# One decoder layer: quantized grouped-query attention with RoPE, then a gated FFN

A Trainium2 kernel in raw Bass, and a series of changes to it. Each change is traced through the code, then its result is given.

The kernel runs 32 units, one for each pair of key/value group and batch, and each unit has four slots, one per query head. PE computes scores, attention, output tiles and the next unit's K, Q and V pieces; ACT takes exponentials and high halves, DVE takes some low halves and adds output tiles into `y`, Pool takes the others and does rope sums and powers, and SP moves data. Output tiles and pieces share the four `ps_p` banks as a ring of 22 entries per unit, numbered by `slot_sequence`. Before PE writes entry e, `bank_free(e)` waits on `o_add`, `piece_dve`, `y_read` or `m_xlo` until entry e − 4 has been consumed. The last unit uses `LAST`, which replaces the pieces by transposes for the normalisation ahead of the FFN, and the FFN then follows.

## The inputs

The reference program's inputs, by name, type and shape:

~~~text
L0_attn_hidden_states: float32 [4, 512, 512]
L0_attn_q_codes: int32 [512, 4096]
L0_attn_q_scales: float32 [4, 4096]
L0_attn_k_codes: int32 [512, 1024]
L0_attn_k_scales: float32 [4, 1024]
L0_attn_v_codes: int32 [512, 1024]
L0_attn_v_scales: float32 [4, 1024]
L0_attn_o_codes: int32 [4096, 512]
L0_attn_o_scales: float32 [32, 512]
L0_ffn_gate_w: int32 [1376, 512]
L0_ffn_gate_s: float32 [1376]
L0_ffn_up_w: int32 [1376, 512]
L0_ffn_up_s: float32 [1376]
L0_ffn_down_w: int32 [512, 1376]
L0_ffn_down_s: float32 [512]
~~~

## The kernel

This version passes the check below. Parts that the changes do not touch are left out, as marked.

~~~python
import math
from contextlib import ExitStack
import concourse.bass as bass
from concourse import mybir
F32 = mybir.dt.float32
F16 = mybir.dt.float16
I32 = mybir.dt.int32
BF16 = mybir.dt.bfloat16
ALU = mybir.AluOpType
ACT = mybir.ActivationFunctionType
AX = mybir.AxisListType.X
P = 128
NB, S, D = 4, 512, 512
NH, NKV, HD = 32, 8, 128
GS = 128
HG = NH // NKV
KT = D // P
TT = S // P
NT = NB * TT
UNITS = NKV * NB
QW, KW = HG * HD, HD
GW = QW + 2 * KW
DFF = 1376
FT = -(-DFF // P)
FLAST = DFF - (FT - 1) * P
CHUNKS = GW // P
CROWS = NKV * CHUNKS
EXACT = 0
TINY = 1e-30
EPS = 1e-5
X_UP = 16.0
W_UP = 1024.0
P_UP = 4096.0
O_UP = 16.0
H_DOWN = 1.0 / 16.0
QK_UP = 16.0
SCORE_SCALE = float(HD) ** -0.5 / (QK_UP * QK_UP)
MASKED = 2.0 ** 30
NO_MINIMUM = 3.0e38
EXP_UP = math.log(P_UP)
GROUPS = ((3,), (2,), (1, 0))
ORDER = (3, 2, 1, 0)
NG = len(GROUPS)
DONE = (1, 2, 4)
S_AT = {3: (0, 0), 2: (1, 0), 1: (2, 0), 0: (2, 256)}
P_AT = {3: 0, 2: 512, 1: 896, 0: 1152}
PW = 1280
BLOCKS = PW // P
RING = 4
FULL = (("K", "Q0"), ("Q1",), ("Q2", "V"), ("Q3",))
LAST = (("Y0",), ("Y1",), ("Y2", "X0"), ("Y3", "X1"))
START = ("K", "Q0", "Q1", "Q2", "V", "Q3")
ROPED = tuple(piece for piece in START if piece != "V")
def slot_sequence(pieces):
    return ("O0", "O1", "O2") + pieces + ("O3",)
def sequence(slots):
    return tuple(x for pieces in slots for x in slot_sequence(pieces))
ENTRIES = len(sequence(FULL))
def place(slots, h, name):
    return sum(len(slot_sequence(p)) for p in slots[:h]) + slot_sequence(slots[h]).index(name)
def bank_of(U_parity, e):
    return (ENTRIES * U_parity + e) % RING
def pieces_before(U):
    return len(START) * (U + 1)
def outs_before(U):
    return HG * KT * U - 3 * KT
def made(U, r, h, slots):
    return [(U + 1, 1 - r, piece, bank_of(r, place(slots, h, piece)), pieces_before(U) + START.index(piece) + 1)
            for piece in slots[h] if piece[0] in "KVQ"]
def made_before(U, r, h, slots):
    return made(U, r, h - 1, slots) if h else made(U - 1, 1 - r, HG - 1, FULL)
def made_two_before(U, r, h, slots):
    return made(U, r, h - 2, slots) if h > 1 else made(U - 1, 1 - r, HG - 2 + h, FULL)
def rope_index(V, piece):
    return len(ROPED) * V + ROPED.index(piece)
ROPE_BUF = {"K": 0, "Q0": 1, "Q1": 2, "Q2": 0, "Q3": 2}
BUF_USERS = {buf: tuple(piece for piece in ROPED if ROPE_BUF[piece] == buf) for buf in range(3)}
def swaps_landed(V, piece):
    users = BUF_USERS[ROPE_BUF[piece]]
    return 32 * (len(users) * V + users.index(piece) + 1)
def buffer_before(V, piece):
    users = BUF_USERS[ROPE_BUF[piece]]
    at = users.index(piece)
    return rope_index(V, users[at - 1]) + 1 if at else rope_index(V - 1, users[-1]) + 1
def after(eng, sem, value):
    if isinstance(value, int) and value <= 0:
        return
    eng.wait_ge(sem, value)
def flat(ap):
    return ap.rearrange("p a w -> p (a w)")
def layer(nc, x, w_codes, w_scales, o_codes, o_scales,
          gate_t, gate_s, up_t, up_s, down_t, down_s, cos_t, sin_t, ident_in, mask_in,
          head_scales, keep_in, scratch, out):
    ctx = ExitStack()
    with ctx:
        def sem(name):
            return ctx.enter_context(nc.semaphore(name))
        def psum(name, shape):
            return ctx.enter_context(nc.psum_tensor(name, shape, F32))
        def sb(name, shape, dt, where=ctx):
            return where.enter_context(nc.sbuf_tensor(name, shape, dt))
        ps_s = psum("ps_s", [P, 3, 512])
        ps_o = psum("ps_o", [P, 512])
        ps_p = psum("ps_p", [P, RING, 512])
        gu_bank = [ps_s[:, 0, :], ps_s[:, 1, :], ps_s[:, 2, :], ps_o[:, :]]
        row_bank = [ps_p[:, 2, :], ps_p[:, 3, :], ps_o[:, :]]
        turn_bank = [ps_p[:, 2, :], ps_p[:, 3, :]]
        y = sb("y", [P, NB, KT, S], F32)
        x_hi = sb("x_hi", [P, KT, NB * S], F16)
# ... lines 110 to 253 left out
        def rows_of(t):
            return y[:, t // TT, :, (t % TT) * P:(t % TT + 1) * P]
        def w_product(n):
            return prob[:, n % 2, 0:GW] if isinstance(n, int) and n < KT else w_scale[:, n % 2, :]
        block = ctx.enter_context(nc.Block())
        @block.sync
        def _(sp):
            def load_x(b):
                sp.dma_start(xs[:, b * TT:(b + 1) * TT, :],
                             x[b].rearrange("(t p) d -> p t d", p=P)).then_inc(x_in[b], 16)
            def load_code(n, buf):
                G, k = (n >> 2) & (NKV - 1), n & (KT - 1)
                sp.dma_start(w_code[:, buf, :],
                             w_codes[bass.ds(G, 1), bass.ds(k * P, P), :].rearrange("a p w -> p (a w)")
                             ).then_inc(w_in[buf], 16)
            def load_scale(n, buf):
                G, k = (n >> 2) & (NKV - 1), n & (KT - 1)
                sp.dma_start(w_scale[:, buf, :],
                             scratch[bass.ds(k, 1), bass.ds(G, 1), :].rearrange("k a w -> (k a) w").to_broadcast([P, GW])
                             ).then_inc(w_in[buf], 16)
# ... lines 274 to 281 left out
            def load_o(m):
                after(sp, o_cent, m)
                sp.sem_inc(sp_passed)
                H = m & (NH - 1)
                sp.dma_start(o_code[:, :], o_codes[bass.ds(H * P, P), :]).then_inc(o_in, 16)
            def swap_halves(V, vpar, piece):
                buf = ROPE_BUF[piece]
                after(sp, rot_sum, buffer_before(V, piece))
# ... lines 290 to 300 left out
            def turn_p_lo(n, hp):
                sp.wait_ge(p_lod, n + 1)
                sp.sem_inc(sp_passed)
                sp.dma_start_transpose(pt_lo[:, hp, :, :], p_lo[:, :]).then_inc(pt_lo_in, 16)
# ... lines 305 to 342 left out
            def load_res(t):
                after(sp, m_res, t - 1)
                sp.dma_start(xres[:, t % 2, :], x[t // TT, (t % TT) * P:(t % TT + 1) * P, :]).then_inc(res_in[t % 2], 16)
            def unit(U, r, slots=FULL, first=False, more=True, last=False):
                for h in range(HG):
                    n = U * HG + h
                    if first and h == 0:
                        swap_halves(0, 0, "Q3")
                    else:
                        for V, vpar, piece, bank, taken in made_before(U, r, h, slots):
                            if piece != "V":
                                swap_halves(V, vpar, piece)
                    turn_p_hi(n, h % 2)
                    turn_p_lo(n, h % 2)
                    if not (first and h < 2):
                        turn_o(n - 2, h % 2)
                    if first:
                        load_o(h + 1)
                    elif h == 0 and not last:
                        load_o(U + HG)
                    if h == 3 and more:
                        load_w(U + 6, r)
                    if last:
                        if h == 0:
                            sp.wait_ge(rot_sum, len(ROPED) * UNITS)
                        load_res(h)
# ... lines 369 to 388 left out
        def _(pool):
# ... lines 390 to 392 left out
            def rstd_batch(b):
                pool.wait_ge(ln_ve, b + 1)
                pool.tensor_tensor(rstd[:, :], ve[:, :], minus_half[:, :], ALU.pow).then_inc(ln_rstd, 1)
            def rope_add(V, vpar, piece, taken):
                buf = ROPE_BUF[piece]
                pool.wait_ge(piece_dve, taken)
                pool.sem_inc(pool_passed)
                pool.wait_ge(swap_in[buf], swaps_landed(V, piece))
                pool.sem_inc(pool_passed)
                pool.tensor_tensor(rot[:, buf, :], rot[:, buf, :], swap[:, buf, :], ALU.add).then_inc(rot_sum, 1)
            def rope_low(V, vpar, piece):
                buf = ROPE_BUF[piece]
                hi, lo = (k_hi[:, vpar, :], k_lo[:, vpar, :]) if piece == "K" else \
# ... lines 406 to 429 left out
            def start_rope(piece):
                rope_add(0, 0, piece, START.index(piece) + 1)
# ... lines 432 to 445 left out
            def power(q):
                pool.wait_ge(m_ve, q + 1)
                pool.tensor_tensor(rstd[:, q % 4:q % 4 + 1], ve[:, q % 4:q % 4 + 1], minus_half[:, 0:1],
                                   ALU.pow).then_inc(m_rstd, 1)
            def unit(U, r, slots, last=False, first=False):
                for h in range(HG):
                    n = U * HG + h
                    p_low(n, h % 2)
                    if first and h < 2:
                        if h == 1:
                            rope_low(0, 0, "Q3")
                    else:
                        o_low(n - 2)
                        for V, vpar, piece, bank, taken in made_two_before(U, r, h, slots):
                            if piece != "V":
                                rope_low(V, vpar, piece)
                    if first and h == 0:
                        start_rope("Q3")
                    else:
                        for V, vpar, piece, bank, taken in made_before(U, r, h, slots):
                            if piece != "V":
                                rope_add(V, vpar, piece, taken)
                    if h == 1 and not last:
                        dequant(U + 5, 1 - r)
                    if last and h:
                        power(2 * h - 1)
                    if last:
                        power(2 * h)
# ... lines 474 to 494 left out
        def _(act):
            def w_high(n, up=1.0):
                act.wait_ge(w_prod, n + 1)
                act.activation(flat(w_hi[:, bass.ds(n & (2 * KT - 1), 1), :]), w_product(n), ACT.Copy,
                               scale=up).then_inc(w_hid, 1)
            def o_centre(m):
                act.wait_ge(o_in, 16 * (m + 1))
                act.activation(flat(wo[:, bass.ds(m & (2 * HG - 1), 1), :]), o_code[:, :], ACT.Copy,
                               bias=-8.0).then_inc(o_cent, 1)
            def xt_high(b):
                for t in range(b * TT, (b + 1) * TT):
                    act.wait_ge(xt_ps, t + 1)
                    act.activation(x_hi[:, :, t * P:(t + 1) * P],
                                   row_bank[t % 3].rearrange("p (k c) -> p k c", k=KT),
                                   ACT.Copy, scale=X_UP).then_inc(xt_hi, 1)
            def rope_high(V, vpar, piece):
                buf = ROPE_BUF[piece]
                if piece == "K":
                    dst = k_hi[:, vpar, :]
                    after(act, s_ps, (V - 1) * HG * NG)
                else:
                    dst = q_hi[:, int(piece[1]), :]
                    after(act, s_ps, ((V - 1) * HG + int(piece[1]) + 1) * NG)
                act.wait_ge(rot_sum, rope_index(V, piece) + 1)
                act.activation(dst, rot[:, buf, :], ACT.Copy).then_inc(rot_hi, 1)
            def v_high(V, vpar, bank, taken):
                act.wait_ge(piece_ps, taken)
                after(act, oq_ps, (V - 1) * HG)
                act.activation(v_hi[:, vpar, :], ps_p[:, bank, :], ACT.Copy,
                               scale=O_UP / (X_UP * W_UP)).then_inc(v_hid, 1)
            def exps(n, hp, g):
                first, count = min(GROUPS[g]), len(GROUPS[g])
                act.wait_ge(low_done, n * TT + DONE[g])
                act.activation(exp_bias[:, hp, first:first + count], low[:, hp, first:first + count], ACT.Copy,
                               bias=EXP_UP).then_inc(bias_done, 1)
                act.wait_ge(bias_done, n * NG + g + 1)
                for i in GROUPS[g]:
                    a, w = P_AT[i], (i + 1) * P
# ... lines 533 to 535 left out
            def p_high(n, hp):
                after(act, pt_hi_in, 16 * n)
                after(act, p_lod, n)
                act.wait_ge(exp_done, (n + 1) * TT)
                act.activation(p_hi[:, :], prob[:, hp, :], ACT.Copy).then_inc(p_hid, 1)
# ... lines 541 to 550 left out
            def rows_out(t, bank):
                act.wait_ge(y_ps, t + 1)
                act.activation(rows_of(t), bank.rearrange("p (k c) -> p k c", k=KT), ACT.Copy).then_inc(y_read, 1)
            def xn_high(t, bank):
                act.wait_ge(m_xt, t + 1)
                act.activation(x_hi[:, :, t * P:(t + 1) * P], bank.rearrange("p (k c) -> p k c", k=KT),
                               ACT.Copy, scale=X_UP).then_inc(m_xhi, 1)
# ... lines 558 to 568 left out
            o_centre(0)
            v_high(0, 0, START.index("V") % 2, START.index("V") + 1)
            rope_high(0, 0, "Q1")
            xt_high(3)
            rope_high(0, 0, "Q2")
            w_high(4, W_UP)
            for g in range(NG):
                exps(0, 0, g)
            p_high(0, 0)
            def ffn_scales():
                act.wait_ge(sc_in, 32)
                act.mul(gate_f[:, :], gate_f[:, :], 1.0 / X_UP).then_inc(sc_cv, 1)
                act.mul(up_f[:, :], up_f[:, :], H_DOWN / X_UP).then_inc(sc_cv, 1)
            def unit(U, r, slots, last=False, first=False):
                for h in range(HG):
                    n = U * HG + h
                    if first and h:
                        o_centre(h)
                    if not (first and h < 2):
                        o_norm(n - 2, (h - 2) % HG)
                    if h == 3 and not last:
                        after(act, o_ps, outs_before(U) + 4)
                        o_centre(U + HG)
                    if h == 2 and not last:
                        act.wait_ge(piece_ps, pieces_before(U))
                        w_high(U + 5)
                    more = not (last and h == HG - 1)
                    if more:
                        exps(n + 1, (h + 1) % 2, 0)
                        exps(n + 1, (h + 1) % 2, 1)
                        exps(n + 1, (h + 1) % 2, 2)
                        p_high(n + 1, (h + 1) % 2)
                    if first and h == 0:
                        rope_high(0, 0, "Q3")
                    else:
                        for V, vpar, piece, bank, taken in made_before(U, r, h, slots):
                            if piece != "V":
                                rope_high(V, vpar, piece)
                    for V, vpar, piece, bank, taken in made(U, r, h, slots):
                        if piece == "V":
                            v_high(V, vpar, bank, taken)
                    for piece in slots[h]:
                        if piece[0] in "XY":
                            (xn_high if piece[0] == "X" else rows_out)(
                                int(piece[1]), ps_p[:, bank_of(r, place(slots, h, piece)), :])
            unit(0, 0, FULL, first=True)
            unit(1, 1, FULL)
# ... lines 616 to 621 left out
            o_norm(UNITS * HG - 1, HG - 1)
            xn_high(TT - 2, ps_p[:, 0, :])
            xn_high(TT - 1, ps_p[:, 1, :])
            act.wait_ge(sc_in, 48)
            act.mul(down_f[:, :], down_f[:, :], 1.0 / H_DOWN).then_inc(sc_cv, 1)
# ... lines 627 to 649 left out
        def _(pe):
# ... lines 651 to 658 left out
            def by_half(weights):
                return weights.rearrange("p (g k) w -> p g k w", g=2)
            def project(V, batch, piece, bank):
                a = QW if piece == "K" else int(piece[1]) * HD
                half = (V >> 2) & 1
                x0 = batch * S
                for k in range(KT):
                    if isinstance(V, int) and V == 0:
                        pe.wait_ge(w_hid if k == EXACT else w_lod, k + 1)
                    wh, wl = (flat(by_half(part)[:, bass.ds(half, 1), k, a:a + HD]) for part in (w_hi, w_lo))
                    xh, xl = x_hi[:, k, x0:x0 + S], x_lo[:, k, x0:x0 + S]
                    pe.matmul(ps_p[:, bank, :], wh, xh, start=(k == 0), stop=False)
                    mm = pe.matmul(ps_p[:, bank, :], wh, xl, start=False, stop=False)
                    if k != EXACT:
                        mm = pe.matmul(ps_p[:, bank, :], wl, xh, start=False, stop=(k == KT - 1))
                mm.then_inc(piece_ps, 1)
            def project_v(V, batch, bank):
                half = (V >> 2) & 1
                x0 = batch * S
                a = QW + KW
                for k in range(KT):
                    wh, wl = (flat(by_half(part)[:, bass.ds(half, 1), k, a:a + HD]) for part in (w_hi, w_lo))
                    for i in range(TT):
                        o = ps_p[:, bank, i * HD:(i + 1) * HD]
                        xh, xl = (part[:, k, x0 + i * P:x0 + (i + 1) * P] for part in (x_hi, x_lo))
                        pe.matmul(o, xh, wh, start=(k == 0 and i == 0), stop=False)
                        pe.matmul(o, xh, wl, start=False, stop=False)
                        mm = pe.matmul(o, xl, wh, start=False, stop=(k == KT - 1 and i == TT - 1))
                mm.then_inc(piece_ps, 1)
            def output(U, h, hp, nt, bank):
                w = flat(by_half(wo)[:, bass.ds((U >> 2) & 1, 1), h, nt * P:(nt + 1) * P])
                pe.matmul(ps_p[:, bank, :], w, flat(ot[:, hp, 0:TT, :]), start=True, stop=False)
                pe.matmul(ps_p[:, bank, :], w, flat(ot[:, hp, TT:2 * TT, :]), start=False, stop=True).then_inc(o_ps, 1)
            def scores(n, U, upar, h, g):
                if g == 0:
                    pe.wait_ge(rot_lo, rope_index(U, f"Q{h}") + 1)
                    after(pe, low_done, n * TT)
                for i in GROUPS[g]:
                    bank, col = S_AT[i]
                    w = (i + 1) * P
                    o = ps_s[:, bank, col:col + w]
                    qh, ql = q_hi[:, h, i * P:(i + 1) * P], q_lo[:, h, i * P:(i + 1) * P]
                    pe.matmul(o, qh, k_hi[:, upar, 0:w], start=True, stop=False)
                    pe.matmul(o, qh, k_lo[:, upar, 0:w], start=False, stop=False)
                    mm = pe.matmul(o, ql, k_hi[:, upar, 0:w], start=False, stop=True)
                mm.then_inc(s_ps, 1)
            def attend(n, upar, hp, v_taken):
                after(pe, oq_norm, n * TT)
                pe.wait_ge(pt_hi_in, 16 * (n + 1))
                pe.wait_ge(pt_lo_in, 16 * (n + 1))
                pe.wait_ge(piece_dve, v_taken)
                for i in ORDER:
                    o = ps_o[:, i * P:(i + 1) * P]
                    for j in range(i + 1):
                        vh, vl = v_hi[:, upar, j * HD:(j + 1) * HD], v_lo[:, upar, j * HD:(j + 1) * HD]
                        ph, pl = (part[:, hp, P_AT[i] // P + j, :] for part in (pt_hi, pt_lo))
                        pe.matmul(o, ph, vh, start=(i == ORDER[0] and j == 0), stop=False)
                        pe.matmul(o, ph, vl, start=False, stop=False)
                        mm = pe.matmul(o, pl, vh, start=False, stop=(i == ORDER[-1]))
                mm.then_inc(oq_ps, 1)
            def turn_y(t, bank):
                for k in range(KT):
                    mm = pe.transpose(bank[:, k * P:(k + 1) * P],
                                      y[:, t // TT, k, (t % TT) * P:(t % TT + 1) * P], ident[:, :])
                mm.then_inc(y_ps, 1)
            def turn_xn(t, bank):
                pe.wait_ge(m_xn, t + 1)
                for k in range(KT):
                    mm = pe.transpose(bank[:, k * P:(k + 1) * P], xn[:, t % 2, k * P:(k + 1) * P], ident[:, :])
                mm.then_inc(m_xt, 1)
            def start_piece(j):
                after(pe, piece_dve, j - 1)
                if j == 0:
                    pe.wait_ge(xt_lo, TT)
                (project_v(0, 0, j % 2) if START[j] == "V" else project(0, 0, START[j], j % 2))
            xt(0)
            start_piece(0)
# ... lines 736 to 740 left out
            start_piece(4)
            for g in range(NG):
                scores(0, 0, 0, 0, g)
            xt(3)
            start_piece(5)
            def unit(U, b, slots, last=False, first=False):
                r = b % 2
                names = sequence(slots)
                idle = place(slots, 3, "O0") if first else 0
                def bank_free(e):
                    if first and e < RING + idle:
                        skipped = [x for x, name in enumerate(names[:idle]) if name[0] == "O"]
                        used = [x for x in range(e) if x not in skipped and bank_of(r, x) == bank_of(r, e)]
                        pe.wait_ge(piece_dve, len(START) + sum(q[0] in "KVQ" for q in names[:used[-1] + 1]) if used
                                   else len(START))
                        return
                    back = e - RING
                    ahead = names[back] if back >= 0 else sequence(FULL)[back]
                    if back < 0:
                        tail = sequence(FULL)[back + 1:] if back < -1 else ()
                        outs = outs_before(U) - sum(q[0] == "O" for q in tail)
                        pieces = pieces_before(U) - sum(q[0] in "KVQ" for q in tail)
                    else:
                        outs = outs_before(U) + sum(q[0] == "O" for q in names[:back + 1])
                        pieces = pieces_before(U) + sum(q[0] in "KVQ" for q in names[:back + 1])
                    if ahead[0] == "O":
                        after(pe, o_add, outs)
                    elif ahead[0] == "Y":
                        pe.wait_ge(y_read, int(ahead[1]) + 1)
                    elif ahead[0] == "X":
                        pe.wait_ge(m_xlo, int(ahead[1]) + 1)
                    else:
                        pe.wait_ge(piece_dve, pieces)
                def out_tile(n, h, nt):
                    if first and h < 3:
                        return
                    e = place(slots, h, f"O{nt}")
                    bank_free(e)
                    if nt == 0:
                        pe.wait_ge(ot_in, 16 * (n - 2))
                    if h < 3:
                        output(U - 1, h + 1, (h + 1) % 2, nt, bank_of(r, e))
                    else:
                        if first:
                            pe.wait_ge(o_cent, 1)
                        elif b == 0 and nt == 0:
                            pe.wait_ge(o_cent, U + HG)
                        output(U, 0, 0, nt, bank_of(r, e))
                for h in range(HG):
                    n = U * HG + h
                    more = not (last and h == HG - 1)
                    nxt = (n + 1, U, r, h + 1) if h < HG - 1 else (n + 1, U + 1, (r + 1) % 2, 0)
                    if h > 1:
                        attend(n - 2, r, h % 2, pieces_before(U - 1) + START.index("V") + 1)
                    elif not first:
                        attend(n - 2, 1 - r, h % 2, pieces_before(U - 2) + START.index("V") + 1)
                    if more:
                        scores(*nxt, 0)
                    out_tile(n, h, 0)
                    if more:
                        scores(*nxt, 1)
                    out_tile(n, h, 1)
                    if more:
                        scores(*nxt, 2)
                    out_tile(n, h, 2)
                    for piece in slots[h]:
                        e = place(slots, h, piece)
                        if first and h == 0:
                            pe.wait_ge(xt_lo, NT)
                        bank_free(e)
                        bank = ps_p[:, bank_of(r, e), :]
                        if piece[0] == "Y":
                            turn_y(int(piece[1]), bank)
                        elif piece[0] == "X":
                            turn_xn(int(piece[1]), bank)
                        else:
                            if b == NB - 1 and piece == START[0]:
                                pe.wait_ge(w_lod, U + 5)
                            if piece == "V":
                                project_v(U + 1, (b + 1) % NB, bank_of(r, e))
                            else:
                                project(U + 1, (b + 1) % NB, piece, bank_of(r, e))
                    out_tile(n, h, 3)
            unit(0, 0, FULL, first=True)
            unit(1, 1, FULL)
            for U in range(2, UNITS - 1):
                unit(U, U % NB, FULL)
            unit(UNITS - 1, NB - 1, LAST, last=True)
            outs = outs_before(UNITS) + 3 * KT
            def last_output(h, nt, bank):
                if nt == 0:
                    pe.wait_ge(ot_in, 16 * ((UNITS - 1) * HG + h + 1))
                output(UNITS - 1, h, h % 2, nt, bank)
            attend(UNITS * HG - 2, (UNITS - 1) % 2, 0, 0)
            pe.wait_ge(m_xlo, 2)
            pe.wait_ge(y_read, TT)
            pe.wait_ge(o_add, outs - 3 * KT)
            for nt in range(KT):
                last_output(1, nt, nt)
            attend(UNITS * HG - 1, (UNITS - 1) % 2, 1, 0)
            pe.wait_ge(o_add, outs - 3 * KT + 1)
            turn_xn(TT - 2, ps_p[:, 0, :])
            pe.wait_ge(o_add, outs - 3 * KT + 2)
            turn_xn(TT - 1, ps_p[:, 1, :])
            for nt in range(KT):
                pe.wait_ge(o_add, outs - 2 * KT)
                if nt == 2:
                    pe.wait_ge(m_xlo, TT)
                last_output(2, nt, (nt + 2) % RING)
            for nt in range(KT):
                pe.wait_ge(o_add, outs - 2 * KT + nt + 1)
                last_output(3, nt, (nt + 2) % RING)
            pe.wait_ge(oq_norm, UNITS * HG * TT)
            pe.wait_ge(ffn_in, 2 * KT * 16)
            for c in range(NB):
                for f in range(FT):
                    j = c * FT + f
                    rows = P if f < FT - 1 else FLAST
                    if f == 0:
                        pe.wait_ge(m_xlo, (c + 1) * TT)
                    if c + 1 < NB and f in (0, 2, 4, 6):
                        t = (c + 1) * TT + f // 2
                        pe.wait_ge(y_read, t)
                        if t == TT:
                            pe.wait_ge(o_add, outs)
                        turn_y(t, turn_bank[0])
                    if c + 1 < NB and f in (4, 6, 8, 10):
                        t = (c + 1) * TT + (f - 4) // 2
                        pe.wait_ge(m_xlo, t)
                        turn_xn(t, turn_bank[1])
                    after(pe, silu_done, j - 1)
                    after(pe, hid_done, j - 1)
# ... lines 873 to 879 left out
                for i in range(TT):
# ... lines 881 to 884 left out
                    for f in range(FT):
                        rows = P if f < FT - 1 else FLAST
                        w = down_w[0:rows, f, :]
                        if i == 0:
                            pe.wait_ge(h_lod, c * FT + f + 1)
                        pe.matmul(ps_p[:, t % 2, :], h_hi[0:rows, f, i * P:(i + 1) * P], w, start=(f == 0), stop=False)
                        mm = pe.matmul(ps_p[:, t % 2, :], h_lo[0:rows, f, i * P:(i + 1) * P], w,
                                       start=False, stop=(f == FT - 1))
                    mm.then_inc(d_ps, 1)
        @block.vector
        def _(dve):
            def w_low(n, up=1.0, exact=False):
                dve.wait_ge(w_hid, n + 1)
                at = bass.ds(n & (2 * KT - 1), 1)
                a = QW + KW if exact else 0
                dve.scalar_tensor_tensor(flat(w_lo[:, at, a:GW]), w_product(n)[:, a:GW], up, flat(w_hi[:, at, a:GW]),
                                         ALU.mult, ALU.subtract).then_inc(w_lod, 1)
# ... lines 902 to 927 left out
            def dequant(n, buf):
                dve.wait_ge(w_in[buf], 32 * ((n >> 1) + 1))
                if isinstance(n, int) and n < KT:
                    after(dve, w_lod, n - 1)
                dve.sem_inc(dve_passed)
# ... lines 933 to 955 left out
            def take(V, vpar, piece, bank, taken):
                if piece == "V":
                    dve.wait_ge(v_hid, V + 1)
                    dve.sem_inc(dve_passed)
                    dve.scalar_tensor_tensor(v_lo[:, vpar, :], ps_p[:, bank, :], O_UP / (X_UP * W_UP),
                                             v_hi[:, vpar, :], ALU.mult, ALU.subtract).then_inc(piece_dve, 1)
                else:
                    buf = ROPE_BUF[piece]
                    dve.wait_ge(piece_ps, taken)
                    dve.sem_inc(dve_passed)
                    after(dve, swap_in[buf], swaps_landed(V, piece) - 32)
                    dve.sem_inc(dve_passed)
                    G = (V >> 2) & (NKV - 1)
                    f = factor[:, bass.ds(NH + G if piece == "K" else G * HG + int(piece[1]), 1)]
                    dve.scalar_tensor_tensor(other[:, buf, :], ps_p[:, bank, :], f, sin[:, :],
                                             ALU.mult, ALU.mult).then_inc(other_done, 1)
                    after(dve, rot_lo, buffer_before(V, piece))
                    dve.sem_inc(dve_passed)
                    dve.scalar_tensor_tensor(rot[:, buf, :], ps_p[:, bank, :], f, cos[:, :],
                                             ALU.mult, ALU.mult).then_inc(piece_dve, 1)
            def start_piece(j):
                if j == 0:
                    dve.wait_ge(table_in, 64)
                take(0, 0, START[j], j % 2, j + 1)
            def add_output(U, b, h, nt, bank, n):
                dve.wait_ge(o_ps, n + 1)
                tile = y[:, b, nt, :]
                scale = wo_scale[:, bass.ds(((U >> 2) & (NKV - 1)) * HG + h, 1), nt]
                dve.scalar_tensor_tensor(tile, ps_p[:, bank, :], scale, tile, ALU.mult, ALU.add).then_inc(o_add, 1)
            def lows(n, hp, g):
                if g == 0:
                    after(dve, p_lod, n - 1)
                    dve.sem_inc(dve_passed)
                dve.wait_ge(s_ps, n * NG + g + 1)
                dve.sem_inc(dve_passed)
                for i in GROUPS[g]:
                    bank, col = S_AT[i]
                    w = (i + 1) * P
                    dve.tensor_tensor_reduce(prob[:, hp, P_AT[i]:P_AT[i] + w], ps_s[:, bank, col:col + w],
                                             mask[:, S - w:], -SCORE_SCALE, NO_MINIMUM, ALU.add, ALU.min,
                                             accum_out=low[:, hp, i:i + 1]).then_inc(low_done, 1)
            def invert(n, h):
                dve.wait_ge(exp_done, (n + 1) * TT)
                dve.reciprocal(inv_sum[:, h, :], exp_sum[:, h % 2, :]).then_inc(inv_done, 1)
# ... lines 1000 to 1028 left out
            dve.wait_ge(mask_set, 1)
            for g in range(NG):
                lows(0, 0, g)
            start_piece(5)
# ... lines 1033 to 1035 left out
            def link(ins):
                step[0] += 1
                ins.then_inc(m_step, 1)
                dve.wait_ge(m_step, step[0])
            def statistics(source):
                q = asked[0] % 4
                asked[0] += 1
                link(dve.bn_stats(stats[:, q, :], source))
                link(dve.bn_aggr(mv[:, q, :], stats[:, q, :]))
                dve.tensor_scalar(ve[:, q:q + 1], mv[:, q, 1:2], EPS, None, ALU.add).then_inc(m_ve, 1)
            def newest():
                dve.wait_ge(m_rstd, asked[0])
                return (asked[0] - 1) % 4
            def rows_first(t):
                dve.wait_ge(y_read, t + 1)
                statistics(rows_of(t))
            def rows_add(t):
                q = newest()
                link(dve.tensor_scalar(rows_of(t), rows_of(t), mv[:, q, 0:1], rstd[:, q:q + 1],
                                       ALU.subtract, ALU.mult))
                dve.wait_ge(res_in[t % 2], 16 * (t // 2 + 1))
                dve.tensor_tensor(rows_of(t), rows_of(t), xres[:, t % 2, :].rearrange("p (k c) -> p k c", k=KT),
                                  ALU.add).then_inc(m_res, 1)
                dve.wait_ge(m_res, t + 1)
                statistics(rows_of(t))
            def to_xn(t):
                q = newest()
                if t == 0:
                    dve.wait_ge(rot_lo, len(ROPED) * UNITS)
                after(dve, m_xt, t - 1)
                dve.tensor_scalar(xn[:, t % 2, :].rearrange("p (k c) -> p k c", k=KT), rows_of(t), mv[:, q, 0:1],
                                  rstd[:, q:q + 1], ALU.subtract, ALU.mult).then_inc(m_xn, 1)
            def xn_low(t, bank):
                dve.wait_ge(m_xhi, t + 1)
                dve.scalar_tensor_tensor(x_lo[:, :, t * P:(t + 1) * P], bank.rearrange("p (k c) -> p k c", k=KT), X_UP,
                                         x_hi[:, :, t * P:(t + 1) * P], ALU.mult, ALU.subtract).then_inc(m_xlo, 1)
            def add_last(h, nt, bank):
                add_output(UNITS - 1, NB - 1, h, nt, bank, outs_before(UNITS) + (h - 1) * KT + nt)
            def unit(U, b, slots, last=False, first=False):
                r = b % 2
                def out_tile(h, nt):
                    bank = bank_of(r, place(slots, h, f"O{nt}"))
                    before = outs_before(U) + h * KT + nt
                    if h > 2:
                        add_output(U, b, 0, nt, bank, before)
                    elif not first:
                        add_output(U - 1, (b - 1) % NB, h + 1, nt, bank, before)
                for h in range(HG):
                    n = U * HG + h
                    hp = (h + 1) % 2
                    more = not (last and h == HG - 1)
                    for g in range(NG):
                        if more:
                            lows(n + 1, hp, g)
                        out_tile(h, g)
                    invert(n, h)
                    if last and h:
                        rows_add(h - 1)
                    for piece in slots[h]:
                        if piece[0] == "X":
                            xn_low(int(piece[1]), ps_p[:, bank_of(r, place(slots, h, piece)), :])
                    for V, vpar, piece, bank, taken in made(U, r, h, slots):
                        if piece != "V":
                            take(V, vpar, piece, bank, taken)
                    out_tile(h, 3)
                    for V, vpar, piece, bank, taken in made(U, r, h, slots):
                        if piece == "V":
                            take(V, vpar, piece, bank, taken)
                    if h == 3 and not last:
                        w_low(U + 5, exact=(b + 5) % KT == EXACT)
                    if last and h:
                        to_xn(h - 1)
                    if last:
                        rows_first(h)
            unit(0, 0, FULL, first=True)
            unit(1, 1, FULL)
            for U in range(2, UNITS - 1):
                unit(U, U % NB, FULL)
            unit(UNITS - 1, NB - 1, LAST, last=True)
            def hidden_low(c, f):
                j = c * FT + f
                rows = P if f < FT - 1 else FLAST
                dve.wait_ge(h_hid, j + 1)
                dve.tensor_tensor(h_lo[0:rows, f, :], hid[0:rows, j % 2, :], h_hi[0:rows, f, :],
                                  ALU.subtract).then_inc(h_lod, 1)
            rows_add(TT - 1)
            for nt in range(KT):
                add_last(1, nt, nt)
            to_xn(TT - 1)
            xn_low(TT - 2, ps_p[:, 0, :])
            xn_low(TT - 1, ps_p[:, 1, :])
            for h in (2, 3):
                for nt in range(KT):
                    add_last(h, nt, (nt + 2) % RING)
            dve.wait_ge(sc_cv, 4)
            def finish(t):
                i = t % TT
                q = newest()
                link(dve.tensor_scalar(z[:, i, :], z[:, i, :], mv[:, q, 0:1], rstd[:, q:q + 1],
                                       ALU.subtract, ALU.mult))
                zi = z[:, i, :].rearrange("p (k c) -> p k c", k=KT)
                dve.tensor_tensor(zi, zi, rows_of(t), ALU.add).then_inc(out_rdy, 1)
            for c in range(NB):
                for f in range(FT):
                    j = c * FT + f
                    rows = P if f < FT - 1 else FLAST
                    if c + 1 < NB and f in (4, 6, 8, 10):
                        xn_low((c + 1) * TT + (f - 4) // 2, turn_bank[1])
                    dve.wait_ge(silu_done, j + 1)
                    dve.wait_ge(u_ps, j + 1)
                    after(dve, h_lod, j - 1)
                    dve.scalar_tensor_tensor(hid[0:rows, j % 2, :], gu_bank[2 * (j % 2) + 1][0:rows, :],
                                             up_f[0:rows, f:f + 1], silu[0:rows, j % 2, :],
# ... lines 1149 to 1160 left out
                for i in range(TT):
                    t = c * TT + i
                    dve.wait_ge(d_ps, t + 1)
                    after(dve, out_dma[i], 16 * c)
                    dve.tensor_tensor(z[:, i, :], ps_p[:, t % 2, :], down_f[:, :], ALU.mult).then_inc(z_done, 1)
                    dve.wait_ge(z_done, t + 1)
                    statistics(z[:, i, :])
                    finish(t)
def rope_tables():
# ... lines 1170 to 1174 left out
    cos, sin = np.cos(angle).T * up, np.sin(angle).T * up
    return np.concatenate([cos, cos]).astype(f32), np.concatenate([sin, -sin]).astype(f32)
def halves(a):
    import numpy as np
    r, c = a.shape
    return np.ascontiguousarray(a.reshape(r, c // HD, HD // 2, 2).transpose(0, 1, 3, 2).reshape(r, c))
def by_group(*arrays):
    import numpy as np
    return np.concatenate([a.reshape(a.shape[0], NKV, -1).transpose(1, 0, 2) for a in arrays], axis=2)
def by_head(a):
    return a.reshape(-1, HD).T
def by_partition(scales):
    import numpy as np
    return np.pad(scales, (0, FT * P - DFF)).reshape(FT, P).T
def kernel(**inputs):
    import numpy as np
# ... lines 1191 to 1194 left out
    arrays = {
# ... lines 1196 to 1206 left out
        "keep_in": np.tile((np.arange(CHUNKS) < (QW + KW) // P).astype(np.float32), NKV)[:, None],
# ... lines 1208 to 1210 left out
    args = [nc.dram_tensor(k, v.shape, mybir.dt.from_np(v.dtype), kind="ExternalInput").ap() for k, v in arrays.items()]
    out = nc.dram_tensor("out", (NB, S, D), F32, kind="ExternalOutput").ap()
    scratch = nc.dram_tensor("scratch", (KT, NKV, GW), F32, kind="Internal").ap()
    layer(nc, *args, scratch, out)
    return run_bass_kernel_spmd(nc, [arrays], core_ids=[0]).results[0]["out"]
~~~

## The check

Each version is built for the chip and then run in the instruction-level simulator with its race detector on. The run must end, and the outputs must be finite and agree with the reference within bounds. A version can fail by a data race (a PSUM bank conflict among them), a semaphore race, a deadlock, NaN or inf, wrong values, a read of memory that it has not written, or a refusal by the build. The simulator fills memory that was never written with NaN and refuses most reads of bytes that still belong to an earlier tile.

## Change 1, to the kernel above

~~~diff
--- before.py
+++ after.py
@@ -52,7 +52,7 @@
 START = ("K", "Q0", "Q1", "Q2", "V", "Q3")
 ROPED = tuple(piece for piece in START if piece != "V")
 def slot_sequence(pieces):
-    return ("O0", "O1", "O2") + pieces + ("O3",)
+    return pieces[:1] + ("O0", "O1", "O2") + pieces[1:] + ("O3",)
 def sequence(slots):
     return tuple(x for pieces in slots for x in slot_sequence(pieces))
 ENTRIES = len(sequence(FULL))
@@ -1084,23 +1084,22 @@
                     n = U * HG + h
                     hp = (h + 1) % 2
                     more = not (last and h == HG - 1)
-                    for g in range(NG):
-                        if more:
+                    if more:
+                        for g in range(NG):
                             lows(n + 1, hp, g)
-                        out_tile(h, g)
                     invert(n, h)
                     if last and h:
                         rows_add(h - 1)
-                    for piece in slots[h]:
-                        if piece[0] == "X":
-                            xn_low(int(piece[1]), ps_p[:, bank_of(r, place(slots, h, piece)), :])
-                    for V, vpar, piece, bank, taken in made(U, r, h, slots):
-                        if piece != "V":
-                            take(V, vpar, piece, bank, taken)
-                    out_tile(h, 3)
-                    for V, vpar, piece, bank, taken in made(U, r, h, slots):
-                        if piece == "V":
-                            take(V, vpar, piece, bank, taken)
+                    taken_now = {item[2]: item for item in made(U, r, h, slots)}
+                    for entry in slot_sequence(slots[h]):
+                        if entry[0] == "O":
+                            out_tile(h, int(entry[1]))
+                        elif entry[0] == "X":
+                            xn_low(int(entry[1]), ps_p[:, bank_of(r, place(slots, h, entry)), :])
+                        elif entry in taken_now and entry != "V":
+                            take(*taken_now[entry])
+                    if "V" in taken_now:
+                        take(*taken_now["V"])
                     if h == 3 and not last:
                         w_low(U + 5, exact=(b + 5) % KT == EXACT)
                     if last and h:
~~~

The change puts the first piece of each slot ahead of O0 in the ring order and makes DVE consume entries in that order with V last, while PE keeps its issue order. Two things are to be checked: whether every wait in `bank_free` names a consumption DVE can reach from work PE has already issued, and whether `idle` in the first unit still yields correct `piece_dve` and `o_add` counts.

Ring entries are now K 0, O0–O2 1–3, Q0 4, O3 5, Q1 6, O0–O2 7–9, O3 10, Q2 11, O0–O2 12–14, V 15, O3 16, Q3 17, O0–O2 18–20, O3 21. PE still issues O0, O1, O2, the pieces, O3. K, Q1, Q2 and Q3 wait for 18 of the unit before, 2, 7 and 13, and O0–O2 also wait only on earlier slots, so PE reaches each first piece without DVE touching this slot's outputs. Q0 and V wait for K and Q2; the O3 entries wait for O0, Q1, O0 and Q3, all issued already. V, taken after O3, is first awaited at 19, one slot later. In `LAST`, O3 at 4 and 9, X0 at 14 and X1 at 20 wait for `y_read`, raised from transposes already issued. Every wait is reachable.

`idle` is 18, so `RING + idle` is 22 and the first branch serves all of unit 0. Outputs 18–21 follow Q1, V, Q0 and Q3: `piece_dve` 9, 11, 8, 12. No output precedes another on a bank. Unit 1's entries 0–3 then wait for `o_add` 1 to 4, matching unit 0's four additions.

Verdict: it passes the check.

Result: the version passed the check.

## Change 2, on top of change 1

~~~diff
--- before.py
+++ after.py
@@ -795,32 +795,28 @@
                     elif not first:
                         attend(n - 2, 1 - r, h % 2, pieces_before(U - 2) + START.index("V") + 1)
                     if more:
-                        scores(*nxt, 0)
-                    out_tile(n, h, 0)
-                    if more:
-                        scores(*nxt, 1)
-                    out_tile(n, h, 1)
-                    if more:
-                        scores(*nxt, 2)
-                    out_tile(n, h, 2)
-                    for piece in slots[h]:
-                        e = place(slots, h, piece)
+                        for g in range(NG):
+                            scores(*nxt, g)
+                    for entry in slot_sequence(slots[h]):
+                        if entry[0] == "O":
+                            out_tile(n, h, int(entry[1]))
+                            continue
+                        e = place(slots, h, entry)
                         if first and h == 0:
                             pe.wait_ge(xt_lo, NT)
                         bank_free(e)
                         bank = ps_p[:, bank_of(r, e), :]
-                        if piece[0] == "Y":
-                            turn_y(int(piece[1]), bank)
-                        elif piece[0] == "X":
-                            turn_xn(int(piece[1]), bank)
+                        if entry[0] == "Y":
+                            turn_y(int(entry[1]), bank)
+                        elif entry[0] == "X":
+                            turn_xn(int(entry[1]), bank)
                         else:
-                            if b == NB - 1 and piece == START[0]:
+                            if b == NB - 1 and entry == START[0]:
                                 pe.wait_ge(w_lod, U + 5)
-                            if piece == "V":
+                            if entry == "V":
                                 project_v(U + 1, (b + 1) % NB, bank_of(r, e))
                             else:
-                                project(U + 1, (b + 1) % NB, piece, bank_of(r, e))
-                    out_tile(n, h, 3)
+                                project(U + 1, (b + 1) % NB, entry, bank_of(r, e))
             unit(0, 0, FULL, first=True)
             unit(1, 1, FULL)
             for U in range(2, UNITS - 1):
~~~

The change makes PE issue all three score groups first and then follow `slot_sequence`, so a slot's first piece precedes O0. Two things are to be checked: whether each `bank_free` wait is met by DVE steps that do not depend on later PE work, and whether the weights read by `project` and the rows of `y` read by `turn_y` are complete at their earlier positions.

PE now issues in ring order, and `bank_free(e)` asks for entry e − 4. DVE walks the same order after `lows`, whose three score groups PE issues ahead of the slot's first entry. DVE departs from the ring once: V is entry 15 but is taken after O3, entry 16. O3 waits for O0 at 12, so PE issues it without V. V's bank returns at 19, O1 of slot 3, by which time DVE can add O3 and bring `piece_dve` to 6(U + 1) + 5. In `LAST`, O1 at 18 waits for `m_xlo` 1 from X0 at 14, one slot earlier. No consumption needs later PE work.

`pe.wait_ge(w_lod, U + 5)` still stands directly before K when `b == NB - 1`, the only place where the weight group changes. `w_low(U + 4)`, at h == 3 of unit U − 1, supplies that count after waiting for `w_hid`.

`turn_y` reads batch 0, whose last addition, in unit 29 slot 2, makes `o_add` 464. Y0 at entry 0 waits for 496 − 12 − 3 = 481, so the rows are complete.

Verdict: it passes the check.

Result: the version passed the check.

## Change 3, to the kernel above

~~~diff
--- before.py
+++ after.py
@@ -52,7 +52,7 @@
 START = ("K", "Q0", "Q1", "Q2", "V", "Q3")
 ROPED = tuple(piece for piece in START if piece != "V")
 def slot_sequence(pieces):
-    return ("O0", "O1", "O2") + pieces + ("O3",)
+    return pieces[:1] + ("O0", "O1", "O2") + pieces[1:] + ("O3",)
 def sequence(slots):
     return tuple(x for pieces in slots for x in slot_sequence(pieces))
 ENTRIES = len(sequence(FULL))
~~~

The change moves the first piece of each slot ahead of O0 in `slot_sequence`, which reassigns `ps_p` banks, and leaves the written order of PE and DVE work alone. Two things are to be checked: whether the `o_add` and `piece_dve` counts in `bank_free` still prove a bank's previous user consumed, and whether PE, ACT and DVE derive the same bank for every entry.

PE issues O0, O1, O2, the pieces, O3; DVE adds O0–O2 between `lows`, then takes the pieces, O3 and V. Within each kind the new ring keeps that order, so the n-th rise of `o_add` or `piece_dve` belongs to the n-th output or piece of the ring. In slot 1, O0 at 7 waits for `outs_before(U)` + 3 (O2 at 3), O1 at 8 for `pieces_before(U)` + 2 (Q0 at 4), O2 at 9 for + 4 outputs (O3 at 5), and O3 at 10 for + 3 pieces (Q1 at 6). Each entry e − 4 was issued earlier. V at 15 is awaited at 19, after DVE's slot 2 ends. In unit 0, `idle` 18 makes outputs 18–21 wait for `piece_dve` 9, 11, 8, 12, after Q1, V, Q0, Q3.

Every ring bank is computed by `bank_of` from `place`: PE's `e`, DVE's `f"O{nt}"`, `made` for `take` and `v_high`, DVE's `xn_low`, and ACT's `rows_out` and `xn_high`. None stores a number. `ENTRIES` stays 22, so two units advance 44, a multiple of four, and parity still carries the ring.

Verdict: it passes the check.

Result: the version passed the check.

## Change 4, on top of change 2

~~~diff
--- before.py
+++ after.py
@@ -52,7 +52,7 @@
 START = ("K", "Q0", "Q1", "Q2", "V", "Q3")
 ROPED = tuple(piece for piece in START if piece != "V")
 def slot_sequence(pieces):
-    return pieces[:1] + ("O0", "O1", "O2") + pieces[1:] + ("O3",)
+    return pieces + ("O0", "O1", "O2", "O3")
 def sequence(slots):
     return tuple(x for pieces in slots for x in slot_sequence(pieces))
 ENTRIES = len(sequence(FULL))
~~~

The change puts all pieces of a slot ahead of its four output tiles in the ring, in PE's issue order and in DVE's loop. Two things are to be checked: whether the first unit's waits stay correct with the new `idle`, and whether the entry that reuses V's bank can get its `piece_dve` count given where DVE calls `take` for V relative to O3.

`place(slots, 3, "O0")` gives `idle` 18, so the first branch covers all 22 entries. The pieces sit at 0, 1, 6, 11, 12 and 17. V at 12 waits for `piece_dve` 7 (K), Q3 at 17 for 8 (Q0), and outputs 18–21 for 9, 10, 11, 12 after Q1, Q2, V, Q3. Outputs of slots 0–2 are skipped on both engines in this unit, so DVE gets to V. Unit 0 holds, leaving `piece_dve` at 12 and four outputs.

Slot 2 is Q2 11, V 12, O0 13, O1 14, O2 15, O3 16, so O3 reuses V's bank. Its `bank_free` waits for `pieces_before(U)` + 5. DVE's loop passes over V through `entry != "V"` and takes it only after the loop, hence after O3.

In unit 1 that wait is 17, and K, Q0, Q1, Q2 have brought `piece_dve` to 16. DVE stands at O3 with `before` = 4 + 8 + 3 = 15, needing `o_ps` 16; PE has issued 15 outputs. PE's 16th output waits for V's take, and V's take comes after that output's addition. The circle is closed and both engines stop.

Verdict: it deadlocks.

Result: the version deadlocked.

~~~text
DeadlockException: Deadlock detected!
simulate(): machine quiescent with 10 timeline(s) still parked — deadlock:
  Core 0: PE waits for DVE, DVE waits for PE.
  Core 0: PE is stuck at I-11218 (Matmult, kernel.py:690): piece_dve (Sem149) is 16 and must be >= 17. DVE I-23698 (TensorScalarPtr, kernel.py:956) would add 1, but comes 2 instructions after I-23695, where DVE is stuck; 175 more instructions would add to it.
  Core 0: DVE is stuck at I-23695 (TensorScalarPtr, kernel.py:980): o_ps (Sem172) is 15 and must be >= 16. PE I-11219 (Matmult, kernel.py:691) would add 1, but comes 1 instruction after I-11218, where PE is stuck; 496 more instructions would add to it.
[cut]
~~~

## Change 5, on top of change 2

~~~diff
--- before.py
+++ after.py
@@ -1080,9 +1080,10 @@
                     n = U * HG + h
                     hp = (h + 1) % 2
                     more = not (last and h == HG - 1)
-                    if more:
-                        for g in range(NG):
+                    for g in range(NG):
+                        if more:
                             lows(n + 1, hp, g)
+                        out_tile(h, g)
                     invert(n, h)
                     if last and h:
                         rows_add(h - 1)
~~~

The change interleaves `out_tile(h, g)` with the `lows` calls in DVE's unit loop and leaves the later loop over `slot_sequence` as it is. Two things are to be checked: whether each output tile is added into `y` exactly once, and whether `o_add` advances by the number that `bank_free` and the closing waits on PE assume.

DVE now calls `out_tile(h, g)` for g = 0, 1, 2, and the loop over `slot_sequence(slots[h])` still calls `out_tile(h, int(entry[1]))` for O0 to O3. O0, O1 and O2 are therefore added twice. Unit 0 adds nothing before h == 3. There both O0 calls compute `before` = −12 + 12 = 0 and wait for `o_ps` 1, which one matmul raised ahead of the first addition. `s_ps` and `piece_ps`, waited for in between, come from scores and Q3, which PE issues before O0; `o_ps` 2 and 3 come from O1 and O2, which wait for `piece_dve` 11 and 8, raised before the first addition; DVE does not wait on `o_add` between the two calls. The second call reads the `y` tile that the first wrote with no semaphore between them: a data race. The Trainium skill, "VectorE: DVE Perf Modes", says an intervening instruction lets such a value land, but on a chip the product would still be counted twice.

The slot also raises `o_add` by seven where `bank_free` counts four. Unit 1's O2 at e = 3 waits for 4, meaning O3, yet the repeated O0 supplies it. That comes later: unit 0's O3 waits for Q3's take, and DVE's next step is the repeated O0.

Verdict: it fails with a data race.

Result: the version failed with a data race.

~~~text
RaceCondition: Single-core race (core 0)
READ(y) without proper synchronization with prior op WRITE(y) which is DVE instruction #147, but this READ is only synchronized with DVE instructions through #144.
Prior Instruction I-23572 : DVE TensorScalarPtr wait:S[o_ps]>=1 out=[dt.float32@y_set:[[8192, 128], [1, 512]]] in=[dt.float32@ps_p_set+1024:[[2048, 128], [1, 512]], dt.float32@wo_scale_set:[[128, 128], [4, 1]], dt.float32@y_set:[[8192, 128], [1, 512]]] op0=AluOpType.mult reverse0=False op1=AluOpType.add reverse1=False apply_transpose=False is_tensor_scalar_addr=False is_scalar_tensor_tensor=True is_tensor_tensor_scan=False negate_second_output=False  update:S[o_add]++1
[cut]
~~~

## Change 6, on top of change 2

~~~diff
--- before.py
+++ after.py
@@ -52,7 +52,7 @@
 START = ("K", "Q0", "Q1", "Q2", "V", "Q3")
 ROPED = tuple(piece for piece in START if piece != "V")
 def slot_sequence(pieces):
-    return pieces[:1] + ("O0", "O1", "O2") + pieces[1:] + ("O3",)
+    return ("O0", "O1", "O2") + pieces + ("O3",)
 def sequence(slots):
     return tuple(x for pieces in slots for x in slot_sequence(pieces))
 ENTRIES = len(sequence(FULL))
~~~

The change returns `slot_sequence` to O0, O1, O2, the pieces, then O3, while PE and DVE keep the loops that walk that order. Two things are to be checked: whether DVE's taking V after O3 leaves every `bank_free` wait reachable, and whether the unit with `LAST` still orders `turn_y`, `turn_xn`, `rows_out` and `xn_low` so that each wait can be met.

The ring is O0–O2 0–2, K 3, Q0 4, O3 5, and so on to Q2 14, V 15, O3 16, O0–O2 17–19, Q3 20, O3 21. O3 at 16 waits for O1 at 12, which DVE adds without V. V's bank returns at 19, O2 of slot 3, with `pieces_before(U)` + 5; PE has issued 16 by then, so DVE can add it and take V. The rest is issued and consumed in ring order. In unit 0, `idle` is 17: entries 17–20 wait for `piece_dve` 9, 10, 11, 8, and entry 21 for `o_add` −12 + 13 = 1. All are reachable.

`LAST` puts Y0 at 3, Y1 8, Y2 13, X0 14, Y3 19, X1 20. O2 at 7, O2 at 12 and O1 at 17 wait for `y_read` 1, 2, 3, each from `rows_out` one slot earlier. X0 waits for O0 at 10 and for `m_xn` 1, set by `to_xn(0)` near the end of DVE's slot 1; X1 needs `to_xn(1)` from slot 2. ACT's `rows_out(2)`, `xn_high(0)` match Y2, X0, and `xn_low(0)` follows O2's addition and raises the `m_xlo` 1 that O2 at 18 waits for. Each wait can be met.

Verdict: it passes the check.

Result: the version passed the check.
